# A change to a kernel

A Trainium2 kernel in raw Bass. Each change is traced through the code before it is run; then its result is given, and at the end why.

## The inputs

From the reference program:

~~~python
kernel_name = 'mk_flamingo_gated_d2_seqx_r2_84a324'
~~~

The reference program's inputs, by name, type and shape:

~~~text
x: float32 [8, 512, 512]
fside_BxSxS_0: float32 [8, 512, 512]
ctx_1024: float32 [8, 77, 512]
g_xattn: float32 [2]
g_ffn: float32 [2]
L0_xattn_Wq: float32 [512, 512]
L0_xattn_Wk: float32 [512, 512]
L0_xattn_Wv: float32 [512, 512]
L0_xattn_Wlq: float32 [512, 512]
L0_xattn_Wlk: float32 [512, 512]
L0_xattn_Wo: float32 [512, 512]
L0_xattn_bo: float32 [512]
L0_ffn_w1: float32 [2048, 512]
L0_ffn_conv_w: float32 [2048, 1, 3]
L0_ffn_conv_b: float32 [2048]
L0_ffn_w2: float32 [512, 2048]
L1_xattn_Wq: float32 [512, 512]
L1_xattn_bq: float32 [512]
L1_xattn_Wk: float32 [512, 512]
L1_xattn_bk: float32 [512]
L1_xattn_Wv: float32 [512, 512]
L1_xattn_bv: float32 [512]
L1_xattn_Wo: float32 [512, 512]
L1_xattn_bo: float32 [512]
L1_ffn_wf: float32 [512, 512]
L1_ffn_uf: float32 [512, 512]
L1_ffn_bf: float32 [512]
L1_ffn_wi: float32 [512, 512]
L1_ffn_ui: float32 [512, 512]
L1_ffn_bi: float32 [512]
L1_ffn_wc: float32 [512, 512]
L1_ffn_uc: float32 [512, 512]
L1_ffn_bc: float32 [512]
L1_ffn_wo: float32 [512, 512]
L1_ffn_uo: float32 [512, 512]
L1_ffn_bo: float32 [512]
L1_ffn_in_c: float32 [512]
~~~

## The kernel

This version passes the check below. Parts that the changes do not touch are left out, as marked.

~~~python
import concourse.bass as bass
from concourse import mybir
from contextlib import ExitStack
F32 = mybir.dt.float32
F32R = mybir.dt.float32r
BF16 = mybir.dt.bfloat16
FP16 = mybir.dt.float16
I8 = mybir.dt.int8
ALU = mybir.AluOpType
ACT = mybir.ActivationFunctionType
AX = mybir.AxisListType.X
P = 128
B = 8
S = 512
D = 512
T = S // P
C = D // P
H = 16
DH = D // H
HG = P // DH
G = 77
# ... lines 22 to 27 left out
def f32(ap):
    return ap.bitcast(F32)
class Steps:
    def __init__(self, sem, turn, per, base=0):
        self.sem, self.turn, self.per, self.base, self.done = sem, turn, per, base, 0
# ... lines 33 to 41 left out
def start_at_one(eng, *sems):
    for sem in sems:
        eng.sem_inc(sem, 1)
class Pass:
# ... lines 46 to 55 left out
    def sb(self, name, shape, dt=F32):
        return self.stack.enter_context(self.nc.sbuf_tensor(f"{self.name}_{name}", shape, dt))
    def ps(self, name, shape):
        return self.stack.enter_context(self.nc.psum_tensor(f"{self.name}_{name}", shape, F32))
    def sem(self, name):
        self.sems.append(self.nc.alloc_semaphore(f"{self.name}_{name}"))
        return self.sems[-1]
    def block(self):
# ... lines 64 to 66 left out
def split3(nc, out, lhs, rhs, ks):
    terms = [(0, 0), (0, 1), (1, 0)]
    for i, k in enumerate(ks):
        for j, (a, b) in enumerate(terms):
            last = nc.tensor.matmul(out, lhs(a, k), rhs(b, k), start=(i == 0 and j == 0),
                                    stop=(i == len(ks) - 1 and j == len(terms) - 1))
    return last
# ... lines 74 to 78 left out
class Weights:
# ... lines 80 to 83 left out
    def load(self, eng):
        for i, (dram, _, _) in enumerate(self.names):
            if i >= 2:
                eng.wait_ge(self.lo_done, i - 1)
            eng.dma_start(self.stages[i % 2], kxn(dram)).then_inc(self.loaded[i % 2], 16)
    def hi(self, act):
        for i, (_, hi, _) in enumerate(self.names):
            act.wait_ge(self.loaded[i % 2], 16 * (i // 2 + 1))
            act.activation(hi, self.stages[i % 2], ACT.Copy).then_inc(self.hi_done, 1)
    def lo(self, dve):
        for i, (_, hi, lo) in enumerate(self.names):
            dve.wait_ge(self.hi_done, i + 1)
            dve.tensor_tensor(lo, self.stages[i % 2], f32(hi), ALU.subtract).then_inc(self.lo_done, 1)
    def wait(self, eng, n=None):
        eng.wait_ge(self.lo_done, len(self.names) if n is None else n)
def context_pass(nc, ctx, Wlq, Wlk, Wk, Wv, bk, bv, wep_s, k1_s, v1_s):
    with Pass(nc, "ctx") as ps:
        W = {n: [ps.sb(f"{n}{h}", [P, C, D], F32R) for h in "hl"] for n in ("lq", "lk", "v")}
# ... lines 102 to 106 left out
        X = ps.sb("x", [G, D])
        XT = ps.sb("xt", [P, C, G])
        XTH = [ps.sb(f"xt{h}", [P, C, G], F32R) for h in "hl"]
# ... lines 110 to 118 left out
        s_x, s_store = ps.sem("x"), ps.sem("store")
        s_mm, s_act, s_dve = ps.sem("mm"), ps.sem("act"), ps.sem("dve")
        PE_N, ACT_N, DVE_N, STORE_N = 6, 9, 5, 48
# ... lines 122 to 124 left out
        block = ps.block()
        @block.sync
        def _(sp):
            start_at_one(sp, s_store)
            w.load(sp)
            sp.dma_start(WK[:], kxn(Wk)).then_inc(s_const, 16)
            sp.dma_start(BK[:], bk.rearrange("(c p) -> p c", p=P), allow_slow_non_contiguous=True).then_inc(s_const, 16)
            sp.dma_start(BV[:], bv.partition_broadcast(G)).then_inc(s_const, 16)
            def load_rows(b):
                sp.dma_start(X[:], ctx[bass.ds(b, 1), :, :].rearrange("o g d -> (o g) d")).then_inc(s_x, 16)
            def store(b):
                sp.wait_ge(s_act, 1 + b * ACT_N + ACT_N)
                sp.wait_ge(s_dve, 1 + b * DVE_N + DVE_N)
                sp.dma_start(wep_s[bass.ds(b, 1), :, :, :].rearrange("o p c n -> (o p) (c n)"),
                             E[:].rearrange("p c j e -> p (c j e)")).then_inc(s_store, 16)
                sp.dma_start(k1_s[bass.ds(b, 1), :, :].rearrange("o p n -> (o p) n"),
                             K[:].rearrange("p c g -> p (c g)")).then_inc(s_store, 16)
                sp.dma_start(v1_s[bass.ds(b, 1), :, :].rearrange("o p n -> (o p) n"), V[:]).then_inc(s_store, 16)
            load_rows(0)
            with sp.Fori(0, B - 1) as b:
                sp.wait_ge(s_mm, 1 + b * PE_N + 1)
                load_rows(b + 1)
                store(b)
            store(B - 1)
            sp.wait_ge(s_store, 1 + B * STORE_N)
        @block.gpsimd
        def _(pool):
            make_identity(pool, ident[:], s_ident)
            pool.memset(E[:], 0.0).then_inc(s_ident, 1)
        @block.tensor
        def _(pe):
# ... lines 156 to 186 left out
        def _(act):
            start_at_one(act, s_act)
            w.hi(act)
            act.wait_ge(s_const, 48)
            act.wait_ge(s_ident, 3)
            with act.Fori(0, B) as b:
                me = Steps(s_act, b, ACT_N, base=1)
                act.wait_ge(s_mm, 1 + b * PE_N + 1)
                me.inc(act.activation(XTH[0][:], xT_ps, ACT.Copy))
                me.inc(act.activation(XT[:], xT_ps, ACT.Copy))
                act.wait_ge(s_mm, 1 + b * PE_N + 2)
                me.inc(act.activation(RQ[:], bank[1][0:G, :], ACT.Copy))
                act.wait_ge(s_store, 1 + b * STORE_N)
                act.wait_ge(s_mm, 1 + b * PE_N + 5)
                for c in range(C):
                    me.inc(act.activation(K[:, c, :], k_ps[:, c, :], ACT.Identity, bias=BK[:, c:c + 1]))
                act.wait_ge(s_mm, 1 + b * PE_N + 6)
                for j in range(0, HG, 2):
                    rows = slice(DH * j, DH * j + DH)
                    me.inc(act.activation(E[rows, :, j, :], e_ps[rows, :, DH * j:DH * j + DH], ACT.Copy))
                me.end()
        @block.vector
        def _(dve):
            start_at_one(dve, s_dve)
            w.lo(dve)
            dve.wait_ge(s_const, 48)
            with dve.Fori(0, B) as b:
                me = Steps(s_dve, b, DVE_N, base=1)
                dve.wait_ge(s_act, 1 + b * ACT_N + 2)
                me.inc(dve.tensor_tensor(XTH[1][:], xT_ps, f32(XTH[0][:]), ALU.subtract))
                dve.wait_ge(s_mm, 1 + b * PE_N + 3)
                me.inc(dve.tensor_copy(RK[:], bank[2][0:G, :]))
                dve.wait_ge(s_mm, 1 + b * PE_N + 4)
                dve.wait_ge(s_store, 1 + b * STORE_N)
                me.inc(dve.tensor_tensor(V[:], bank[3][0:G, :], BV[:], ALU.add))
                dve.wait_ge(s_mm, 1 + b * PE_N + 6)
                for j in range(1, HG, 2):
                    rows = slice(DH * j, DH * j + DH)
                    me.inc(dve.tensor_copy(E[rows, :, j, :], e_ps[rows, :, DH * j:DH * j + DH]))
                me.end()
class LayerNorm:
    DVE_N = 3 * T + 1
    def __init__(self, ps, X, XN):
        self.X, self.XN = X, XN
# ... lines 231 to 242 left out
    def rows(self, dve, b, me):
        self.moments(dve, me)
        self.scale(dve, b, me)
# ... lines 246 to 263 left out
def attention_pass(nc, x, f, Wq, Wk, Wv, wep_s, o_s):
# ... lines 265 to 295 left out
    with Pass(nc, "att") as ps:
        W = {n: [ps.sb(f"w{n}{h}", [P, C, D], F32R) for h in "hl"] for n in "qkv"}
# ... lines 298 to 300 left out
        X = ps.sb("x", [P, T, D])
        F = ps.sb("f", [P, T, D])
        XT = [ps.sb(f"xt{h}", [P, C, S], F32R) for h in "hl"]
        FT = [ps.sb(f"ft{h}", [P, C, S], F32R) for h in "hl"]
        QF = [ps.sb(f"raw{i}", [P, S]) for i in range(2)]
        WR = ps.sb("wr", [P, C, P])
        QT = [[ps.sb(f"q{h}{i}", [P, S], F32R) for i in range(C)] for h in "hl"]
        KT = [[ps.sb(f"k{h}{i}", [P, S], F32R) for i in range(C)] for h in "hl"]
# ... lines 309 to 319 left out
        pj_ps = [ps.ps(f"pj{i}", [P, 512]) for i in range(2)]
        w = Weights(ps, [(Wq, W["q"][0][:], W["q"][1][:]), (Wk, W["k"][0][:], W["k"][1][:]),
                         (Wv, W["v"][0][:], W["v"][1][:])], [E[0][:], E[1][:]])
        ln = LayerNorm(ps, X, X)
        shift = ps.sb("shift", [P, T])
        ROWS_N = 2 * T + 2
# ... lines 326 to 328 left out
        s_x, s_f, s_store, s_dve = (ps.sem(n) for n in ("x", "f", "store", "dve"))
# ... lines 330 to 334 left out
        block = ps.block()
# ... lines 336 to 342 left out
        def heads(j):
# ... lines 344 to 356 left out
        def _(sp):
            def rows(a, b):
                return a[bass.ds(b, 1), :, :].rearrange("o (t p) d -> p (o t) d", p=P)
# ... lines 360 to 366 left out
            def store(b, c):
# ... lines 368 to 406 left out
        def _(pool):
            make_identity(pool, ident[:], s_ident)
            ln.pool_setup(pool)
            pool.memset(ones[:], 1.0).then_inc(s_ones, 1)
            pool.memset(f32(share[:]), 1.0).then_inc(s_ones, 1)
            for i in range(2):
                pool.memset(MX[i][:], 0.0).then_inc(s_ones, 1)
            ln.pool_power(pool, 0)
            def step(turn, i):
                n = turn * C + i
                if i == 3 and here(turn) < B - 2:
                    ln.pool_power(pool, turn + 2)
                pool.wait_ge(s_exp, n * T + 2)
                wait_some(pool, made["sum"], n)
                pool.tensor_tensor(ES[:], E[0][:], E[1][:], ALU.add).then_inc(s_sum, 1)
                for k in (2, 3):
                    pool.wait_ge(s_exp, n * T + k + 1)
                    pool.wait_ge(s_sum, n * 3 + k - 1)
                    pool.tensor_tensor(ES[:], ES[:], E[k][:], ALU.add).then_inc(s_sum, 1)
            clock(pool, step, lambda: ln.pool_power(pool, 1), lambda: None)
        @block.tensor
        def _(pe):
# ... lines 429 to 536 left out
        def _(act):
# ... lines 538 to 601 left out
        def _(dve):
# ... lines 603 to 687 left out
        last = pe.matmul(out[:, t * P:t * P + P], columns[:, t:t + 1].broadcast_to([P, P]), ident,
                         start=True, stop=True)
    return last
def quantised_ffn_pass(nc, x, o_s, gx, Wo, bo, g, w1, w2, conv_w, conv_b, x2_s):
    GROUPS = HT // HG
    PAIRS = HT // 2
    with Pass(nc, "ffn") as ps:
        W1 = ps.sb("w1", [P, C, HID], BF16)
        W2 = ps.sb("w2", [P, HT, D], BF16)
        WO = [ps.sb(f"wo{h}", [P, C, D], F32R) for h in "hl"]
# ... lines 698 to 702 left out
        BO = ps.sb("bo", [P, D], F32R)
        TG = ps.sb("tg", [P, 2])
# ... lines 705 to 713 left out
        X = ps.sb("x", [P, T, D])
        XM = ps.sb("xm", [P, T, D])
        XR = ps.sb("xr", [P, T, D])
        XN = ps.sb("xn", [P, T, D])
# ... lines 718 to 735 left out
        ln = LayerNorm(ps, X, XN)
# ... lines 737 to 740 left out
        s_x, s_o, s_store = ps.sem("x"), ps.sem("o"), ps.sem("store")
        s_ohi, s_olo, s_x1, s_xadd, s_rows, s_cols = (ps.sem(n) for n in ("ohi", "olo", "x1", "xadd", "rows", "cols"))
# ... lines 743 to 746 left out
        s_amT, s_scaled, s_quant, s_y, s_out = (ps.sem(n) for n in ("amT", "scaled", "quant", "y", "out"))
        ROWS_N = ln.DVE_N + 5 + T + 1
# ... lines 749 to 753 left out
        block = ps.block()
# ... lines 755 to 761 left out
        def _(sp):
# ... lines 763 to 786 left out
            def store(b):
# ... lines 788 to 808 left out
        def _(pool):
            make_identity(pool, ident[:], s_ident)
            pool.wait_ge(s_ident, 2)
            pool.tensor_copy(identb[:], ident[:]).then_inc(s_ident, 1)
            pool.memset(ones[:], 1.0).then_inc(s_ident, 1)
            pool.memset(AM[:, 0, :], 0.0).then_inc(s_ident, 1)
            pool.memset(less_round[:], -ROUND).then_inc(s_ident, 1)
            for i in range(2):
                pool.memset(HS[i][:, :, 0:1], 0.0).then_inc(s_ident, 1)
                pool.memset(HS[i][:, :, S + 1:S + 2], 0.0).then_inc(s_ident, 1)
            pool.memset(f32(pick[:]), 0.0).then_inc(s_ident, 1)
            pool.wait_ge(s_ident, 11)
            pool.memset(f32(pick[0:1, :]), 1.0).then_inc(s_ident, 1)
            pool.wait_ge(s_ident, 12)
            pool.memset(f32(pick[DH:DH + 1, :]), 1.0).then_inc(s_ident, 1)
            pool.wait_ge(s_ident, 13)
            ln.pool_setup(pool)
            with pool.Fori(0, B) as b:
                ln.pool_power(pool, b)
        @block.tensor
        def _(pe):
# ... lines 830 to 975 left out
        def _(act):
# ... lines 977 to 1027 left out
            def whole(b, group):
# ... lines 1029 to 1031 left out
                act.activation(SQ[:, HG * group:HG * group + HG, :], S8[group % 2][:], ACT.Copy).then_inc(s_quant, 1)
            def handed_on(b, back):
                if back:
                    if not known(b, 2):
                        act.wait_ge(s_store, (b - 1) * T * 16)
                    act.wait_ge(s_xm, b)
                    act.activation(XR[:], XM[:], ACT.Copy).then_inc(s_xr, 1)
                    act.wait_ge(s_xr, b)
                act.wait_ge(s_rows, (b + 1) * ROWS_N)
                act.activation(XM[:], X[:], ACT.Copy).then_inc(s_xm, 1)
# ... lines 1042 to 1072 left out
            act.wait_ge(s_store, (B - 1) * T * 16)
            act.wait_ge(s_xm, B)
            act.activation(XR[:], XM[:], ACT.Copy).then_inc(s_xr, 1)
# ... lines 1076 to 1078 left out
        def _(dve):
# ... lines 1080 to 1087 left out
            dve.tensor_reduce(diagonal[:], ident[:].rearrange("p (j q) -> p q j", j=HG), AX, ALU.add).then_inc(s_dg, 1)
# ... lines 1089 to 1092 left out
            def columns(me, A, R, Q, F, undone):
# ... lines 1094 to 1099 left out
            def row_tile(a, t, me):
                if t == 0:
                    dve.wait_ge(s_x, a * 16 + 16)
                dve.wait_ge(s_x1, a * T + t + 1)
                dve.scalar_tensor_tensor(X[:, t, :], (a_ps, b_ps)[t % 2][:], TGX[:, 0:1], X[:, t, :],
                                         ALU.mult, ALU.add).then_inc(s_xadd, 1)
# ... lines 1106 to 1149 left out
            dve.tensor_scalar(undo[:, 1:2], undo[:, 1:2], TG[:, 0:1], None, ALU.mult).then_inc(s_act0, 1)
            dve.wait_ge(s_act0, 2)
            dve.wait_ge(s_ternary, 4)
            def low_half(a):
                dve.wait_ge(s_ohi, a + 1)
                dve.tensor_tensor(OL[:], f32(OL[:]), f32(OH[:]), ALU.subtract).then_inc(s_olo, 1)
# ... lines 1156 to 1169 left out
            def fold(b):
# ... lines 1171 to 1175 left out
                dve.sem_inc(s_am, 1)
            def token_maxima(b):
# ... lines 1178 to 1181 left out
                if not known(b, 1):
                    dve.wait_ge(s_row2, b)
                    dve.wait_ge(s_out, b * T)
# ... lines 1185 to 1193 left out
            def out_rows(b, t, front):
# ... lines 1195 to 1198 left out
                dve.scalar_tensor_tensor(XR[:, t, :], (a_ps, b_ps)[bank][:], F2[:, t:t + 1], XR[:, t, :],
                                         ALU.mult, ALU.add).then_inc(s_out, 1)
            def turn(b, back, front, after):
                rows = Steps(s_rows, b + 1, ROWS_N)
# ... lines 1203 to 1262 left out
def context_attention_pass(nc, x2_s, g, Wq, bq, Wo, bo, k1_s, v1_s, x3_s):
# ... lines 1264 to 1293 left out
    with Pass(nc, "xat") as ps:
        W = {n: [ps.sb(f"w{n}{h}", [P, C, D], F32R) for h in "hl"] for n in "qo"}
        ident = ps.sb("ident", [P, P])
        BQ = ps.sb("bq", [P, C])
        BO = ps.sb("bo", [P, D])
        TG = ps.sb("tg", [P, 2])
        X = ps.sb("x", [P, T, D])
        XN = ps.sb("xn", [P, T, D])
        XR = ps.sb("xr", [P, T, D])
        XT = [ps.sb(f"xt{h}", [P, C, S], F32R) for h in "hl"]
        QT = ps.sb("qt", [P, C, S])
        AT = [ps.sb(f"at{h}", [P, C, S], F32R) for h in "hl"]
# ... lines 1306 to 1316 left out
        pj_ps = [ps.ps(f"pj{i}", [P, 512]) for i in range(2)]
        s_v4 = s_ps[:, :, 0:T * G].rearrange("p j (t g) -> p j t g", t=T)
        w = Weights(ps, [(Wq, W["q"][0][:], W["q"][1][:]), (Wo, W["o"][0][:], W["o"][1][:])], [XR[:], XN[:]])
        ln = LayerNorm(ps, X, XN)
        s_ident, s_cols, s_act0, s_pool = (ps.sem(n) for n in ("ident", "cols", "act0", "pool"))
        s_x, s_xr, s_v, s_store, s_dve = (ps.sem(n) for n in ("x", "xr", "v", "store", "dve"))
# ... lines 1323 to 1329 left out
        block = ps.block()
# ... lines 1331 to 1353 left out
        def _(sp):
            start_at_one(sp, s_store)
            sp.dma_start(BO[:], bo.partition_broadcast(P)).then_inc(s_cols, 16)
            sp.dma_start(TG[:], g.partition_broadcast(P)).then_inc(s_cols, 16)
            sp.dma_start(BQ[:], bq.rearrange("(c p) -> p c", p=P), allow_slow_non_contiguous=True).then_inc(s_cols, 16)
            def rows(a, b):
                return a[bass.ds(b, 1), :, :].rearrange("o (t p) d -> p (o t) d", p=P)
            def load_x(b):
                sp.dma_start(X[:], rows(x2_s, b)).then_inc(s_x, 16)
            def load_keys(b, half):
                sp.dma_start(K[:, 2 * half:2 * half + 2, :].rearrange("p c n -> p (c n)"),
                             k1_s[bass.ds(b, 1), :, 2 * G * half:2 * G * half + 2 * G]
                             .rearrange("o p n -> p (o n)")).then_inc(s_k[half], 16)
            def load_values(b):
                sp.dma_start(V[:].rearrange("r c j n -> r (c j n)"),
                             v1_s[bass.ds(b, 1), :, :].rearrange("o r n -> r (o n)")).then_inc(s_v, 16)
            def store(b):
                sp.wait_ge(taken["out"], b * T + T)
                sp.dma_start(rows(x3_s, b), XR[:]).then_inc(s_store, 16)
            def turn(b, first, last):
# ... lines 1374 to 1382 left out
                if not first:
                    store(b - 1)
                    sp.wait_ge(s_store, b * 16 + 1)
                    sp.dma_start(XR[:], rows(x2_s, b)).then_inc(s_xr, 16)
            load_x(0)
            w.load(sp)
# ... lines 1389 to 1391 left out
            sp.wait_ge(s_dve, ln.DVE_N)
            load_x(1)
            w.wait(sp)
            sp.dma_start(XR[:], rows(x2_s, 0)).then_inc(s_xr, 16)
            sp.wait_ge(s_dve, 2 * ln.DVE_N)
            load_x(2)
            turn(0, True, False)
            with sp.Fori(0, B - 3) as i:
                sp.wait_ge(s_dve, (i + 3) * ln.DVE_N)
# ... lines 1401 to 1404 left out
            store(B - 1)
            sp.wait_ge(s_store, B * 16 + 1)
        @block.gpsimd
        def _(pool):
            make_identity(pool, ident[:], s_ident)
            ln.pool_setup(pool)
            ln.pool_power(pool, 0)
            pool.wait_ge(s_act0, 1)
            pool.tensor_scalar(BO[:], BO[:], TG[:, 1:2], None, ALU.mult).then_inc(s_pool, 1)
            pool.wait_ge(s_pool, 1)
            def group(b, c):
                last = isinstance(b, int) and b >= B - 2
                i = quad(b, c)
                pool.wait_ge(s_rd, i + 1)
                wait_some(pool, s_pt, i * HG - HG)
                pool.tensor_tensor(PR[c % 2][:].rearrange("p j t g -> p (j t) g"), E[c % 2][:],
                                   RD[c % 2][:].unsqueeze(2).broadcast_to([P, HG * T, G]),
                                   ALU.mult).then_inc(s_nrm, 1)
                if c == 3:
                    pool.wait_ge(s_xr, b * 16 + 16)
                    pool.tensor_tensor(XR[:], XR[:], BO[:].unsqueeze(1).broadcast_to([P, T, D]),
                                       ALU.add).then_inc(s_bo, 1)
                if c == 2 and not last:
                    ln.pool_power(pool, b + 2)
            clock(pool, group, lambda: ln.pool_power(pool, 1), lambda: None)
        @block.tensor
        def _(pe):
            pe.wait_ge(s_ident, 2)
            w.wait(pe)
            def job(turn, task):
# ... lines 1435 to 1439 left out
                if kind == "x":
                    pe.wait_ge(s_dve, (b + 1) * ln.DVE_N)
                    for t in range(T):
                        last = pe.transpose(out[:, t * P:t * P + P], XN[:, t, i * P:i * P + P], ident[:])
                elif kind == "q":
                    pe.wait_ge(taken["x"], b * C + C)
                    last = split3(nc, out, lambda h, k: W["q"][h][:, k, i * P:i * P + P],
                                  lambda h, k: XT[h][:, k, :], range(C))
                elif kind == "out":
                    pe.wait_ge(taken["att"], b * C + C)
                    last = split3(nc, out, lambda h, k: AT[h][:, k, i * P:i * P + P],
# ... lines 1451 to 1458 left out
            def scores(b, c):
# ... lines 1460 to 1462 left out
                for t in range(T):
                    for j in range(HG):
                        rows = slice(DH * j, DH * j + DH)
                        last = pe.matmul(s_ps[:, j, t * G:t * G + G], QT[rows, c, t * P:t * P + P], K[rows, c, :],
# ... lines 1467 to 1475 left out
            def group(b, c):
                last = isinstance(b, int) and b == B - 1
# ... lines 1478 to 1499 left out
        @block.scalar
        def _(act):
            act.wait_ge(s_cols, 48)
            act.activation(TG[:], TG[:], ACT.Tanh).then_inc(s_act0, 1)
            w.hi(act)
            def job(turn, task):
# ... lines 1506 to 1510 left out
                if kind == "x":
                    wait_some(act, made["q"], b * C)
                    act.activation(XT[0][:, i, :], src, ACT.Copy).then_inc(s_xhi, 1)
                elif kind == "q":
                    if not (isinstance(b, int) and b == 0):
                        act.wait_ge(s_s, quad(b - 1, i) + 1)
                    act.activation(QT[:, i, :], src, ACT.Identity, bias=BQ[:, i:i + 1]).then_inc(taken["q"], 1)
                else:
                    wait_some(act, made["out"], b * C)
                    act.activation(AT[0][:, i, :], src, ACT.Copy).then_inc(s_ahi, 1)
            def taken_out(b, d, j):
                act.wait_ge(s_pt, b * H + HG * d + j + 1)
                wait_some(act, made["att"], quad(b, d) - 1)
                act.activation(PT[d % 2][j][:], pt_ps[j % 2][0:G, :], ACT.Copy).then_inc(s_pte, 1)
# ... lines 1525 to 1549 left out
        @block.vector
        def _(dve):
            w.lo(dve)
            dve.wait_ge(s_act0, 1)
            dve.wait_ge(s_x, 16)
            ln.rows(dve, 0, Steps(s_dve, 0, ln.DVE_N))
            def job(turn, task):
                kind, i, b = task
                src = bank(turn, task)
                if kind == "out":
                    dve.wait_ge(s_bo, b + 1)
                    dve.wait_ge(made["out"], b * C + i + 1)
                    dve.scalar_tensor_tensor(XR[:, i, :], src, TG[:, 1:2], XR[:, i, :],
                                             ALU.mult, ALU.add).then_inc(taken["out"], 1)
                elif kind != "q":
                    halves, high = {"x": (XT, s_xhi), "att": (AT, s_ahi)}[kind]
# ... lines 1566 to 1568 left out
            def minus_max(b, c):
# ... lines 1570 to 1574 left out
                dve.tensor_tensor(SM[c % 2][:], s_v4, MX[c % 2][:].unsqueeze(3).broadcast_to([P, HG, T, G]),
                                  ALU.add).then_inc(s_sub, 1)
            def sums(b, c):
# ... lines 1578 to 1580 left out
                dve.tensor_reduce(SU[c % 2][:], E[c % 2][:], AX, ALU.add).then_inc(s_sum, 1)
                dve.wait_ge(s_sum, i + 1)
                dve.reciprocal(RD[c % 2][:], SU[c % 2][:]).then_inc(s_rd, 1)
            def normalise(b, part, first=False):
                me = Steps(s_dve, b, ln.DVE_N)
                if part == 0:
                    dve.wait_ge(s_x, b * 16 + 16)
# ... lines 1588 to 1592 left out
            def group(b, c):
                last = isinstance(b, int) and b >= B - 2
# ... lines 1595 to 1606 left out
                    job(-1, task)
                for part in range(2):
                    normalise(1, part)
            def late():
# ... lines 1611 to 1621 stand in the diff
        C0 = ps.sb("c0", [P, C])
        CC = ps.sb("cc", [P, C, 2], F32R)
        ones = ps.sb("ones", [2, 2])
        BO = ps.sb("bo", [P, D])
        X = ps.sb("x", [P, T, D])
        XN = ps.sb("xn", [P, T, D])
        XT = [ps.sb(f"xt{h}", [P, C, S], F32R) for h in "hl"]
        C2 = ps.sb("c2", [P, C, S])
        CH = [ps.sb(f"c{h}", [P, C, S], F32R) for h in "hl"]
        GA = ps.sb("ga", [P, 5, S])
# ... lines 1632 to 1661 stand in the diff
            dve.scalar_tensor_tensor(names[i][1][1][:], whole_stages[stage_of(i)], names[i][2],
                                     f32(names[i][1][0][:]), ALU.mult, ALU.subtract).then_inc(s_wlo, 1)
        @block.sync
        def _(sp):
            start_at_one(sp, s_store)
            def rows(a, b):
                return a[bass.ds(b, 1), :, :].rearrange("o (t p) d -> p (o t) d", p=P)
            sp.dma_start(X[:], rows(x3_s, 0)).then_inc(s_x, 16)
            load(sp, 0)
            load(sp, 1)
            sp.dma_start(C0[:], in_c.rearrange("(c p) -> p c", p=P), allow_slow_non_contiguous=True).then_inc(s_cols, 16)
            for n in range(3):
# ... lines 1674 to 1693 stand in the diff
            pool.memset(ones[:], 1.0).then_inc(s_ident, 1)
            ln.pool_setup(pool)
            with pool.Fori(0, B) as b:
                ln.pool_power(pool, b)
        @block.tensor
        def _(pe):
# ... lines 1700 to 1724 stand in the diff
                    for i, (a, c) in enumerate(((0, 0), (0, 1), (1, 0))):
                        last = pe.matmul(g_ps[m % 2][n][:], W[n][a][:, k, m * P:m * P + P],
                                         R[c][:, k, :], start=(part == 0 and k == 0 and i == 0),
                                         stop=((part == 1 or alone) and k == C - 1 and i == 2))
                return last
# ... lines 1730 to 1737 stand in the diff
                        for half in range(2):
                            last = pe.matmul(pj_ps[n % 2][0:2, :], CC[:, k, :], WU[n][half][:, k, :],
                                             start=(k == 0 and half == 0), stop=(k == C - 1 and half == 1))
                    last.then_inc(s_u0, 1)
                pe.wait_ge(s_u0row, 3)
                for n in range(3):
                    for m in range(C):
                        last = pe.matmul(pj_ps[1][:, n * C + m:n * C + m + 1], U0[n][:, m * P:m * P + P],
# ... lines 1746 to 1765 stand in the diff
                        gate_part(m, n, 0, False)
                    if m == 0:
                        pe.wait_ge(s_clo, b * C)
                    for n in range(3):
# ... lines 1770 to 1774 left out
            with pe.Fori(0, B - 2) as i:
# ... lines 1776 to 1778 left out
            pe.wait_ge(s_wlo, NW)
            for t in range(T):
                if t >= 2:
                    pe.wait_ge(s_ycd, t - 1)
                split3(nc, pj_ps[t % 2][:], lambda h, k: CH[h][:, k, t * P:t * P + P],
                       lambda h, k: WX[0][h][:, k, :], range(C)).then_inc(s_yc, 1)
        def state_high(act, turn, c):
            act.wait_ge(s_c2, turn * C + c + 1)
# ... lines 1787 to 1796 stand in the diff
            rows_high(0)
            act.wait_ge(s_cols, 80)
            act.activation(CC[:, :, 0], C0[:], ACT.Copy, scale=2.0).then_inc(s_cc, 1)
# ... lines 1800 to 1810 stand in the diff
                        rows_high(b + 1)
                    for n in range(3):
                        act.wait_ge(s_g, b * 12 + 3 * m + n + 1)
                        if m == 0:
                            act.wait_ge(s_c2, b * C + C)
                        else:
                            act.wait_ge(s_c2, b * C + C + m)
                        bias = B0[:, n, m:m + 1] if isinstance(b, int) and b == 0 else BG[n][:, m:m + 1]
                        act.activation(GT[n], g_ps[m % 2][n][:], ACT.Tanh, bias=bias,
                                       scale=0.5 if n < 2 else 1.0).then_inc(s_gt, 1)
# ... lines 1821 to 1841 stand in the diff
        @block.vector
        def _(dve):
            first = Steps(s_dve, 0, ln.DVE_N)
            dve.wait_ge(s_x, 16)
            ln.rows(dve, 0, first)
            def rows_low(a):
                for c in range(C):
                    dve.wait_ge(s_hi, a * C + c + 1)
                    dve.tensor_tensor(XT[1][:, c, :], pj_ps[c % 2][:], f32(XT[0][:, c, :]),
                                      ALU.subtract).then_inc(s_lo, 1)
            low_half(dve, 0)
            low_half(dve, 1)
# ... lines 1854 to 1862 stand in the diff
            dve.wait_ge(s_act0, 2)
            dve.wait_ge(s_u0col, 1)
            for n in range(3):
                last = dve.scalar_tensor_tensor(B0[:, n, :], pj_ps[1][:, n * C:n * C + C], 0.5 if n < 2 else 1.0,
                                                BG[n][:], ALU.mult, ALU.add)
            last.then_inc(s_b0, 1)
            def turn(b, more):
                me = Steps(s_dve, b + 1, ln.DVE_N)
                for m in range(C):
                    if more and m == 1:
# ... lines 1873 to 1879 stand in the diff
                    dve.wait_ge(s_gt, 1 + b * 12 + 3 * m + 1)
                    dve.scalar_tensor_tensor(A1, GT[0], 1.0, C2[:, m, :], ALU.add, ALU.mult).then_inc(s_fc, 1)
                    dve.wait_ge(s_gt, 1 + b * 12 + 3 * m + 3)
                    dve.scalar_tensor_tensor(A2, GT[1], 1.0, GT[2], ALU.add, ALU.mult).then_inc(s_ig, 1)
                    dve.wait_ge(s_ig, b * C + m + 1)
                    dve.wait_ge(s_fc, b * C + m + 1)
                    dve.scalar_tensor_tensor(C2[:, m, :], A1, 0.5, A2, ALU.mult, ALU.add).then_inc(s_c2, 1)
                for c in range(C):
                    state_low(dve, b + 1, c)
                if more:
# ... lines 1890 to 1932 stand in the diff
                        act.dma_start(rows(out, i, r - 1), X[r - 1][:]).then_inc(s_store[r - 1], 16)
            for r in range(RING):
# ... lines 1935 to 1948 stand in the diff
    def scratch(name, shape):
        return nc.dram_tensor(name, shape, F32).ap()
# ... lines 1951 to 1957 stand in the diff
                   routers, heads)
    quantised_ffn_pass(nc, I["x"], heads, I["g_xattn"], I["L0_xattn_Wo"], I["L0_xattn_bo"], I["g_ffn"],
# ... lines 1960 to 1969 stand in the diff
def kernel(**inputs):
    import numpy as _np
    import concourse.bacc as _bacc
# ... lines 1973 to 1984 left out
~~~

## The check

Each version is built for the chip and then run in the instruction-level simulator with its race detector on. The run must end, and the outputs must be finite and agree with the reference within bounds. A version can fail by a data race, a semaphore race, a deadlock, NaN or inf, wrong values, a read of memory that it has not written, or a refusal by the build. The simulator fills memory that was never written with NaN and refuses most reads of bytes that still belong to an earlier tile. The race detector takes semaphore waits and drains, with what follows from them, as order. Queue order serves between TensorE's matmuls and transposes, except in the row-tile case below; on another engine it does not order a compute instruction's write after an earlier compute instruction's read, whatever the distance. It also counts as data races, when nothing orders them, two engines on one PSUM bank and 32-partition quadrant, reads included; two matmuls from different row tiles of one tiling mode into one bank and quadrant; and two Pool instructions in which different Q7 cores both read or both write the same 16 partitions, the cores being counted from each operand's start partition. A wait on an engine's compute instruction covers its earlier compute instructions. Most reads of SBUF or PSUM bytes last written under another tensor's name are refused, padding included.

## Change 1, to the kernel above

~~~diff
--- before.py
+++ after.py
@@ -1611,11 +1611,10 @@
                 for task in LATE:
                     job(B, task)
             clock(dve, group, ahead, late)
-def recurrence_pass(nc, x3_s, gates, wo, uo, bo, in_c, z_s, YC):
+def recurrence_pass(nc, x3_s, gates, wo, uo, bo, in_c, xt_s, WO, YC):
     with Pass(nc, "rec") as ps:
         WX = [[ps.sb(f"wx{n}{h}", [P, C, D], F32R) for h in "hl"] for n in range(3)]
         WU = [[ps.sb(f"wu{n}{h}", [P, C, D], F32R) for h in "hl"] for n in range(3)]
-        WO = [ps.sb(f"wo{h}", [P, C, D], F32R) for h in "hl"]
         ident = ps.sb("ident", [P, P])
         BG = [ps.sb(f"bg{n}", [P, C]) for n in range(3)]
         B0 = ps.sb("b0", [P, 3, C])
@@ -1632,30 +1631,30 @@
         GT = [GA[:, n, :] for n in range(3)]
         A1 = GA[:, 3, :]
         A2 = GA[:, 4, :]
-        Z = ps.sb("z", [P, T, D])
-        U0 = [Z[0:2, n, :] for n in range(3)]
+        U0T = ps.sb("u0", [2, 3, S])
+        U0 = [U0T[:, n, :] for n in range(3)]
         g_ps = [[ps.ps(f"g{n}{i}", [P, 512]) for n in range(3)] for i in range(2)]
         pj_ps = [ps.ps(f"pj{i}", [P, 512]) for i in range(2)]
         s_ident, s_cols, s_act0, s_dve0 = (ps.sem(n) for n in ("ident", "cols", "act0", "dve0"))
         ln = LayerNorm(ps, X, XN)
-        s_wl = [ps.sem(f"wl{i}") for i in range(3)]
+        s_wl = [ps.sem(f"wl{i}") for i in range(4)]
         s_whi, s_wlo = ps.sem("whi"), ps.sem("wlo")
-        s_x, s_store, s_dve, s_pj, s_hi, s_lo, s_z = (
-            ps.sem(n) for n in ("x", "store", "dve", "pj", "hi", "lo", "z"))
+        s_x, s_store, s_dve, s_pj, s_hi, s_lo = (
+            ps.sem(n) for n in ("x", "store", "dve", "pj", "hi", "lo"))
         s_g, s_gt, s_fc, s_ig, s_c2, s_chi, s_clo = (ps.sem(n) for n in ("g", "gt", "fc", "ig", "c2", "chi", "clo"))
         s_yc, s_ycd = ps.sem("yc"), ps.sem("ycd")
         s_cc, s_u0, s_u0row, s_u0col, s_b0 = (ps.sem(n) for n in ("cc", "u0", "u0row", "u0col", "b0"))
-        names = [(wo, WO, 1.0)] + [(gates[n][0], WX[n], 1.0) for n in range(3)] + \
-                [(gates[n][1], WU[n], 0.5) for n in range(3)] + [(uo, WX[0], 0.5)]
-        NW = len(names)
-        whole_stages = [GA[:, 0:C, :], C2[:], XN[:]]
+        names = [(gates[n][0], WX[n], 1.0) for n in range(3)] + \
+                [(gates[n][1], WU[n], 0.5) for n in range(3)] + [(wo, WO, 1.0), (uo, WX[0], 0.5)]
+        NW, NG = len(names), 6
+        whole_stages = [GA[:, 0:C, :], C2[:], X[:], XN[:]]
         block = ps.block()
         def stage_of(i):
-            return 2 if i == NW - 1 else i % 2
+            return i % 2 if i < NG else i - NG + 2
         def load(eng, i):
             eng.dma_start(whole_stages[stage_of(i)], kxn(names[i][0])).then_inc(s_wl[stage_of(i)], 16)
         def high_half(act, i):
-            act.wait_ge(s_wl[stage_of(i)], 16 if i == NW - 1 else 16 * (i // 2 + 1))
+            act.wait_ge(s_wl[stage_of(i)], 16 if i >= NG else 16 * (i // 2 + 1))
             act.activation(names[i][1][0][:], whole_stages[stage_of(i)], ACT.Copy, scale=names[i][2]).then_inc(s_whi, 1)
         def low_half(dve, i):
             dve.wait_ge(s_whi, i + 1)
@@ -1674,20 +1673,24 @@
                 sp.dma_start(BG[n][:], gates[n][2].rearrange("(c p) -> p c", p=P),
                              allow_slow_non_contiguous=True).then_inc(s_cols, 16)
             sp.dma_start(BO[:], bo.partition_broadcast(P)).then_inc(s_cols, 16)
-            for i in range(2, NW - 1):
+            for i in range(2, NG):
                 sp.wait_ge(s_wlo, i - 1)
                 load(sp, i)
             def store(b):
-                sp.wait_ge(s_z, 1 + b * T + T)
-                sp.dma_start(rows(z_s, b), Z[:]).then_inc(s_store, 16)
+                sp.wait_ge(s_lo, b * C + C)
+                for h in range(2):
+                    sp.dma_start(xt_s[h][bass.ds(b, 1), :, :].rearrange("o p n -> (o p) n"),
+                                 f32(XT[h][:]).rearrange("p c n -> p (c n)")).then_inc(s_store, 16)
             with sp.Fori(0, B - 1) as b:
                 sp.wait_ge(s_dve, (b + 1) * ln.DVE_N)
                 sp.dma_start(X[:], rows(x3_s, b + 1)).then_inc(s_x, 16)
                 store(b)
-            sp.wait_ge(s_pj, (B - 1) * 2 * C + C)
-            load(sp, NW - 1)
+            sp.wait_ge(s_dve, B * ln.DVE_N)
+            load(sp, NG)
+            sp.wait_ge(s_pj, B * C)
+            load(sp, NG + 1)
             store(B - 1)
-            sp.wait_ge(s_store, 1 + B * 16)
+            sp.wait_ge(s_store, 1 + B * 32)
         @block.gpsimd
         def _(pool):
             make_identity(pool, ident[:], s_ident)
@@ -1700,25 +1703,15 @@
             pe.wait_ge(s_ident, 3)
             def transposed_rows(a, c):
                 pe.wait_ge(s_dve, (a + 1) * ln.DVE_N)
-                if c < 2:
-                    pe.wait_ge(s_z, 1 + a * T)
-                    if isinstance(a, int) and a == 1:
-                        pe.wait_ge(s_b0, 1)
-                else:
+                if c == 0 and isinstance(a, int) and a == 1:
+                    pe.wait_ge(s_b0, 1)
+                if c >= 2 or not isinstance(a, int) or a:
                     pe.wait_ge(s_lo, a * C + c - 1)
                 for t in range(T):
                     last = pe.transpose(pj_ps[c % 2][:, t * P:t * P + P], XN[:, t, c * P:c * P + P], ident[:])
                 last.then_inc(s_pj, 1)
             for c in range(C):
                 transposed_rows(0, c)
-            def rows_out(b):
-                for t in range(T):
-                    if t == 0:
-                        pe.wait_ge(s_lo, b * C + C)
-                    if t >= 2:
-                        pe.wait_ge(s_z, 1 + b * T + t - 1)
-                    split3(nc, pj_ps[t % 2][:], lambda h, k: XT[h][:, k, t * P:t * P + P],
-                           lambda h, k: WO[h][:, k, :], range(C)).then_inc(s_pj, 1)
             def gate_part(m, n, part, alone):
                 W, R = ((WX, XT), (WU, CH))[part]
                 for k in range(C):
@@ -1730,8 +1723,8 @@
             def first_state():
                 pe.wait_ge(s_cc, 2)
                 for n in range(3):
-                    pe.wait_ge(s_wlo, 5 + n)
-                    pe.wait_ge(s_z, 1 + T)
+                    pe.wait_ge(s_wlo, 4 + n)
+                    pe.wait_ge(s_lo, C)
                     if n == 2:
                         pe.wait_ge(s_u0row, 1)
                     for k in range(C):
@@ -1746,20 +1739,19 @@
                                          ones[:, 0:1], start=True, stop=True)
                 last.then_inc(s_u0col, 1)
             def first_turn():
-                pe.wait_ge(s_wlo, 1)
-                rows_out(0)
+                pe.wait_ge(s_lo, C)
                 for m in range(C):
                     pe.wait_ge(s_gt, 1 + (3 * m - 3 if m >= 2 else 0))
                     for n in range(3):
                         if m == 0:
-                            pe.wait_ge(s_wlo, 2 + n)
+                            pe.wait_ge(s_wlo, 1 + n)
                         gate_part(m, n, 0, True).then_inc(s_g, 1)
                     if m == 1:
                         first_state()
                 for c in range(C):
                     transposed_rows(1, c)
             def turn(b, more):
-                rows_out(b)
+                pe.wait_ge(s_lo, b * C + C)
                 for m in range(C):
                     pe.wait_ge(s_gt, 1 + b * 12 + (3 * m - 3 if m >= 2 else 0))
                     for n in range(3):
@@ -1787,10 +1779,12 @@
             act.activation(CH[0][:, c, :], C2[:, c, :], ACT.Copy).then_inc(s_chi, 1)
         @block.scalar
         def _(act):
-            start_at_one(act, s_z, s_gt)
+            start_at_one(act, s_gt)
             def rows_high(a):
+                if not isinstance(a, int) or a:
+                    act.wait_ge(s_store, 1 + a * 32)
                 for c in range(C):
-                    act.wait_ge(s_pj, a * 2 * C + c + 1)
+                    act.wait_ge(s_pj, a * C + c + 1)
                     act.activation(XT[0][:, c, :], pj_ps[c % 2][:], ACT.Copy).then_inc(s_hi, 1)
             high_half(act, 0)
             high_half(act, 1)
@@ -1800,11 +1794,6 @@
             for n in range(2):
                 act.mul(BG[n][:], BG[n][:], 0.5).then_inc(s_act0, 1)
             high_half(act, 2)
-            def rows_z(b):
-                act.wait_ge(s_store, 1 + b * 16)
-                for t in range(T):
-                    act.wait_ge(s_pj, b * 2 * C + C + t + 1)
-                    act.activation(Z[:, t, :], pj_ps[t % 2][:], ACT.Copy).then_inc(s_z, 1)
             def gates_and_state(b, more):
                 for m in range(C):
                     if m == C - 1 and more:
@@ -1821,21 +1810,18 @@
                 for c in range(C):
                     act.wait_ge(s_g, b * 12 + 12)
                     state_high(act, b + 1, c)
-            rows_z(0)
-            for i in range(3, NW - 1):
+            for i in range(3, NG):
                 high_half(act, i)
-            act.wait_ge(s_store, 17)
             for n in range(3):
                 act.wait_ge(s_u0, n + 1)
                 act.activation(U0[n], pj_ps[n % 2][0:2, :], ACT.Copy).then_inc(s_u0row, 1)
             act.wait_ge(s_b0, 1)
             gates_and_state(0, True)
             with act.Fori(0, B - 2) as i:
-                rows_z(i + 1)
                 gates_and_state(i + 1, True)
-            rows_z(B - 1)
+            high_half(act, NG)
             gates_and_state(B - 1, False)
-            high_half(act, NW - 1)
+            high_half(act, NG + 1)
         def state_low(dve, turn, c):
             dve.wait_ge(s_chi, turn * C + c + 1 - C)
             dve.tensor_tensor(CH[1][:, c, :], C2[:, c, :], f32(CH[0][:, c, :]), ALU.subtract).then_inc(s_clo, 1)
@@ -1854,9 +1840,9 @@
             rows_low(0)
             dve.wait_ge(s_cc, 1)
             dve.scalar_tensor_tensor(CC[:, :, 1], C0[:], 2.0, f32(CC[:, :, 0]), ALU.mult, ALU.subtract).then_inc(s_cc, 1)
-            for i in range(2, NW - 1):
+            for i in range(2, NG):
                 low_half(dve, i)
-            dve.wait_ge(s_wlo, NW - 1)
+            dve.wait_ge(s_wlo, NG)
             for c in range(C):
                 dve.tensor_scalar(C2[:, c, :], C0[:, c:c + 1].broadcast_to([P, S]), 2.0, None,
                                   ALU.mult).then_inc(s_c2, 1)
@@ -1873,7 +1859,7 @@
                         dve.wait_ge(s_x, (b + 2) * 16)
                         ln.moments(dve, me)
                     if more and m == 2:
-                        dve.wait_ge(s_pj, b * 2 * C + C)
+                        dve.wait_ge(s_pj, b * C + C)
                         ln.scale(dve, b + 1, me)
                     if more and m == 3:
                         rows_low(b + 1)
@@ -1890,43 +1876,63 @@
                     me.end()
             with dve.Fori(0, B - 1) as b:
                 turn(b, True)
+            low_half(dve, NG)
             turn(B - 1, False)
-            low_half(dve, NW - 1)
+            low_half(dve, NG + 1)
             for t in range(T):
                 dve.wait_ge(s_yc, t + 1)
                 dve.tensor_tensor(YC[:, t, :], pj_ps[t % 2][:], BO[:], ALU.add).then_inc(s_ycd, 1)
             dve.wait_ge(s_ycd, T)
-def output_pass(nc, x3_s, z_s, g, YC, out):
+def output_pass(nc, x3_s, xt_s, g, WO, YC, out):
     RING = 4
     with Pass(nc, "out") as ps:
         TG = ps.sb("tg", [P, 2])
         X = [ps.sb(f"x{i}", [P, T, D]) for i in range(RING)]
+        XT = [[ps.sb(f"xt{h}{i}", [P, C, S], F32R) for h in "hl"] for i in range(RING)]
         Z = [ps.sb(f"z{i}", [P, T, D]) for i in range(RING)]
+        z_ps = [ps.ps(f"zp{i}", [P, T, 512]) for i in range(2)]
         s_tg, s_tanh = ps.sem("tg"), ps.sem("tanh_g")
         s_load = [ps.sem(f"load{i}") for i in range(RING)]
+        s_rows = [ps.sem(f"rows{i}") for i in range(RING)]
         s_store = [ps.sem(f"store{i}") for i in range(RING)]
-        s_add, s_th, s_out = ps.sem("add"), ps.sem("th"), ps.sem("out")
+        s_z, s_add, s_th, s_out = ps.sem("z"), ps.sem("add"), ps.sem("th"), ps.sem("out")
         TURNS = B // RING
+        ADDED = 2
         def rows(a, i, r):
             return a[bass.ds(i * RING + r, 1), :, :].rearrange("o (t p) d -> p (o t) d", p=P)
         block = ps.block()
         @block.sync
         def _(sp):
-            sp.dma_start(TG[:], g.partition_broadcast(P)).then_inc(s_tg, 16)
             with sp.Fori(0, TURNS) as i:
                 for r in range(RING):
+                    sp.wait_ge(s_z, i * RING + r + 1)
+                    for h in range(2):
+                        sp.dma_start(f32(XT[r][h][:]).rearrange("p c n -> p (c n)"),
+                                     xt_s[h][bass.ds(i * RING + r, 1), :, :].rearrange("o p n -> (o p) n")
+                                     ).then_inc(s_load[r], 16)
                     sp.wait_ge(s_store[r], 1 + i * 16)
-                    sp.dma_start(X[r][:], rows(x3_s, i, r)).then_inc(s_load[r], 16)
-                    sp.dma_start(Z[r][:], rows(z_s, i, r)).then_inc(s_load[r], 16)
+                    sp.dma_start(X[r][:], rows(x3_s, i, r)).then_inc(s_rows[r], 16)
+        @block.tensor
+        def _(pe):
+            pe.sem_inc(s_z, RING)
+            with pe.Fori(0, TURNS) as i:
+                for r in range(RING):
+                    pe.wait_ge(s_load[r], i * 32 + 32)
+                    pe.wait_ge(s_add, i * RING + r - 1 + ADDED)
+                    for t in range(T):
+                        last = split3(nc, z_ps[r % 2][:, t, :], lambda h, k: XT[r][h][:, k, t * P:t * P + P],
+                                      lambda h, k: WO[h][:, k, :], range(C))
+                    last.then_inc(s_z, 1)
         @block.scalar
         def _(act):
             start_at_one(act, *s_store)
+            act.dma_start(TG[:], g.partition_broadcast(P)).then_inc(s_tg, 16)
             act.wait_ge(s_tg, 16)
             act.activation(TG[:], TG[:], ACT.Tanh).then_inc(s_tanh, 1)
             with act.Fori(0, TURNS) as i:
                 for r in range(RING + 1):
                     if r < RING:
-                        act.wait_ge(s_add, i * RING + r + 1)
+                        act.wait_ge(s_add, i * RING + r + 1 + ADDED)
                         act.activation(Z[r][:], Z[r][:], ACT.Tanh).then_inc(s_th, 1)
                     if r:
                         act.wait_ge(s_out, i * RING + r)
@@ -1935,14 +1941,16 @@
                 act.wait_ge(s_store[r], 1 + TURNS * 16)
         @block.vector
         def _(dve):
+            dve.sem_inc(s_add, ADDED)
             dve.wait_ge(s_tanh, 1)
             with dve.Fori(0, TURNS) as i:
                 for r in range(RING + 1):
                     if r < RING:
-                        dve.wait_ge(s_load[r], i * 32 + 32)
-                        dve.tensor_tensor(Z[r][:], Z[r][:], YC, ALU.add).then_inc(s_add, 1)
+                        dve.wait_ge(s_z, i * RING + r + 1 + RING)
+                        dve.tensor_tensor(Z[r][:], z_ps[r % 2][:], YC, ALU.add).then_inc(s_add, 1)
                     if r:
                         dve.wait_ge(s_th, i * RING + r)
+                        dve.wait_ge(s_rows[r - 1], i * 16 + 16)
                         dve.scalar_tensor_tensor(X[r - 1][:], Z[r - 1][:], TG[:, 1:2], X[r - 1][:],
                                                  ALU.mult, ALU.add).then_inc(s_out, 1)
 def build(nc, I, out):
@@ -1951,7 +1959,8 @@
     routers = scratch("routers", (B, P, C, P))
     context_keys = scratch("context_keys", (B, P, C * G))
     context_values = scratch("context_values", (B, G, D))
-    heads, x2, x3, z = (scratch(n, (B, S, D)) for n in ("heads", "x2", "x3", "z"))
+    heads, x2, x3 = (scratch(n, (B, S, D)) for n in ("heads", "x2", "x3"))
+    columns = [scratch(f"columns_{h}", (B, P, C * S)) for h in "hl"]
     context_pass(nc, I["ctx_1024"], I["L0_xattn_Wlq"], I["L0_xattn_Wlk"], I["L1_xattn_Wk"],
                  I["L1_xattn_Wv"], I["L1_xattn_bk"], I["L1_xattn_bv"], routers, context_keys, context_values)
     attention_pass(nc, I["x"], I["fside_BxSxS_0"], I["L0_xattn_Wq"], I["L0_xattn_Wk"], I["L0_xattn_Wv"],
@@ -1960,10 +1969,12 @@
                        I["L0_ffn_w1"], I["L0_ffn_w2"], I["L0_ffn_conv_w"], I["L0_ffn_conv_b"], x2)
     context_attention_pass(nc, x2, I["g_xattn"], I["L1_xattn_Wq"], I["L1_xattn_bq"], I["L1_xattn_Wo"],
                            I["L1_xattn_bo"], context_keys, context_values, x3)
-    with nc.sbuf_tensor("final_state_part", [P, T, D], F32) as YC:
+    with ExitStack() as kept:
+        YC = kept.enter_context(nc.sbuf_tensor("final_state_part", [P, T, D], F32))
+        WO = [kept.enter_context(nc.sbuf_tensor(f"out_weights_{h}", [P, C, D], F32R)) for h in "hl"]
         recurrence_pass(nc, x3, [(I["L1_ffn_w" + n], I["L1_ffn_u" + n], I["L1_ffn_b" + n]) for n in "fic"],
-                        I["L1_ffn_wo"], I["L1_ffn_uo"], I["L1_ffn_bo"], I["L1_ffn_in_c"], z, YC[:])
-        output_pass(nc, x3, z, I["g_ffn"], YC[:], out)
+                        I["L1_ffn_wo"], I["L1_ffn_uo"], I["L1_ffn_bo"], I["L1_ffn_in_c"], columns, WO, YC[:])
+        output_pass(nc, x3, columns, I["g_ffn"], WO, YC[:], out)
 _TRANSPOSED = ("L0_ffn_w1", "L0_ffn_w2", "L1_xattn_Wq", "L1_xattn_Wk", "L1_xattn_Wv", "L1_xattn_Wo",
                "L1_ffn_wf", "L1_ffn_uf", "L1_ffn_wi", "L1_ffn_ui", "L1_ffn_wc", "L1_ffn_uc",
                "L1_ffn_wo", "L1_ffn_uo")
~~~

### Trace

1. Hunks in order.
- Recurrence head: `WO` becomes an argument, `z_s` becomes `xt_s`.
- `Z` (8 KiB per partition) becomes `U0T` [2,3,S] (6 KiB). `s_wl` grows to 4 and `s_z` goes. `names` is reordered with wo at index 6 and uo at 7. `NG` = 6, and `X` joins the stages.
- sync: `store` now writes both `XT` halves, 32 per turn. Two late weight loads go into `X` and `XN`.
- tensor: `rows_out` removed; `transposed_rows` waits on `s_lo`; the `s_wlo` numbers shift.
- scalar: `rows_z` removed; `rows_high` waits on `s_store`; wo's high half comes before the last turn.
- vector: limits `NG`; `s_pj` counted as `b * C + C`; wo's low half placed before `turn(B - 1, False)`.
- Output pass: new `XT` ring, `z_ps` (2 × 4 banks), `s_rows`, `s_z`, `ADDED`, and a tensor engine body.
- Build: `columns` in DRAM; `YC` and `WO` kept over both passes.

2. Space. In the recurrence `WO` only moves outward, and Z to U0T saves 2 KiB. The output pass holds X 32 + XT 64 + Z 32 + WO 16 + YC 8 = 152 KiB plus a small TG, far below about 208. PSUM: `z_ps` is 2 × 8 KiB = 16 KiB, exactly the eight banks.

3. Weight numbering. The gate weights are 0..2, so `pe.wait_ge(s_wlo, 1 + n)` is right. The u weights are 3..5, so `4 + n` is right. Stages for i < 6 alternate GA and C2, and `16 * (i // 2 + 1)` gives 16, 16, 32, 32, 48, 48. The refill wait `s_wlo >= i - 1` frees stage i-2. Index 6 takes `X` on `s_wl[2]`, index 7 takes `XN` on `s_wl[3]`, each at 16. C2 is overwritten only after `dve.wait_ge(s_wlo, NG)`, which covers all six.

4. Are `pj_ps` banks reused too early without `s_z`? For a=0, c=0,1 are first uses; c=2 waits `s_lo >= 1` and c=3 waits 2. For a=1, c=0 waits `s_lo >= 3`, which is row 0's c=2, the last of row 0's readers of bank 0; c=1 waits 4. A middle row, a=4, c=0 waits 15 = 3·4+3, again the last bank 0 reader. The scalar engine's reads precede through `s_hi`. Row 1 also follows `first_state`, and `s_b0` closes the vector read of `pj_ps[1]`, itself after `s_u0row` 3 and `s_u0col`. `first_state` waits `s_lo >= C` before its first write. The closing `s_yc` products come after the last turn's `s_lo >= 32`.

5. `s_pj` now counts four per row. `rows_high(a)` waits `a * C + c + 1`, which for a=7 goes up to 32. `ln.scale` for row b+1 waits `b * C + C`, all transposes of row b, before `XN` is rewritten.

6. Can `XT` be overwritten while its store DMA reads? `rows_high(1)` waits `s_store >= 33`: start value 1 plus both stores of row 0. The vector writes to `XT[1]` wait on `s_hi`, which follows. Can row a's own increments satisfy the wait for row a? No: `store(a)` needs `s_lo >= a*C + C`, produced after `rows_high(a)`. The gate products of the printed first turn precede the transposes in the tensor stream, and `rows_high` waits on those. For later turns the tail of the tensor `turn` is left out; the printed lines do not settle its placement, and the diff leaves it unchanged.

7. Does the new store wait close a cycle? `store(0)` needs `s_dve >= N` and `s_lo >= 4`, both reached before turn 0's gates. `store(6)` needs `s_lo >= 28`, from turn 5. `rows_high(7)` in turn 6 then waits 225 = 1 + 7·32, which store(6) brings. No producer of these waits on `rows_high(7)`.

8. Late loads. `load(sp, NG)` follows `s_dve >= 8N`, so the last LayerNorm read of X is done. `load(sp, NG + 1)` follows `s_pj >= 32`, so `XN` has been transposed for the last time. The scalar engine reaches `high_half(act, NG)` after turn 6 and the vector engine reaches `low_half(dve, NG)` after its turn 6. The sync loads wait on nothing from turn 7. uo's write to `WX[0]` still follows the last turn's `s_g >= 96`. The tensor engine's `s_wlo >= NW` holds back the closing products.

9. `U0T` is written by the scalar engine for all three n and read after `s_u0row >= 3`, under one name. The removed `act.wait_ge(s_store, 17)` guarded Z only, which no longer exists.

10. Are the DMA operands legal? The store and the load use `f32(...)` on the SBUF side, and `columns` in DRAM is F32, so neither casts. The Trainium skill's DMA page says casting is tied to GpSimd and that a float32r destination always casts; the bitcast avoids that. The bits were rounded in the recurrence and return unchanged.

11. Output `XT` slots. With `s_z` starting at 4, turn n loads at `s_z >= n + 1`: n=0..3 immediately, n=4 at 5, when product 0 has finished. `s_load[r]` gets two DMAs per trip and the next pair follows the tensor engine's use, so 32 and 64 are unambiguous.

12. `z_ps`. The tensor engine waits `s_add >= n + 1`; with start 2, n=2 waits 3, the add of turn 0. The vector engine waits `s_z >= n + 5`, product n. Each product stays in its own bank, and the add reads four banks; the Trainium skill's advanced details state that one instruction may read several PSUM banks. It has one PSUM input, with `YC` in SBUF.

13. Is `Z[r]` rewritten by the vector engine before its own earlier `scalar_tensor_tensor` read has finished? Z's load formerly carried this order through `s_store`; that load is gone. For n=4 the vector engine has waited `s_th >= 4`, and tanh 3 follows the scalar engine's `s_out` wait of 2, so reads 0 and 1 are done: this covers n=4 and n=5. For n=6 the wait `s_th >= 5` precedes; tanh 4 follows `s_out >= 4`, which covers reads 2 and 3, and n=7 likewise. The order therefore survives by way of the scalar engine.

14. `X[r]` reload still follows `s_store[r]`, and the final combine now waits on `s_rows[r - 1]`. At trip 1 sync loads `XT[0]` before waiting for the store, so product 4 is not held up. The store of turn 0 needs only work of trip 0. No cycle appears. `TG` moves to the scalar queue with its wait kept.

15. Weighing. The riskiest new access is the vector write to `Z[r]` in the second trip, which lost the load that ordered it; `act.wait_ge(s_out, i * RING + r)` before later tanhs, with the vector wait on `s_th`, closes it. The `XT` overwrite is closed by `act.wait_ge(s_store, 1 + a * 32)`. Arithmetic and halves are the same as before. No fault was found, so the forecast is that the version passes, with a little doubt left for the omitted lines.

Verdict before the run: it passes the check (chance of passing: 85 in 100).

### Result

The version passed the check. It also gave the right result on a Trainium2 chip.

## Why change 1 passed

A near version failed with a data race:

~~~text
RaceCondition: Single-core race (core 0)
WRITE(out_z0) without proper synchronization with prior op READ(out_z0) which is DVE instruction #1706, but this WRITE is only synchronized with DVE instructions through #1704.
[cut]
~~~

From that version to this one:

~~~diff
--- before.py
+++ after.py
@@ -1890,5 +1890,5 @@
         X = [ps.sb(f"x{i}", [P, T, D]) for i in range(RING)]
         XT = [[ps.sb(f"xt{h}{i}", [P, C, S], F32R) for h in "hl"] for i in range(RING)]
-        Z = [ps.sb(f"z{i}", [P, T, D]) for i in range(2)]
+        Z = [ps.sb(f"z{i}", [P, T, D]) for i in range(RING)]
         z_ps = [ps.ps(f"zp{i}", [P, T, 512]) for i in range(2)]
         s_tg, s_tanh = ps.sem("tg"), ps.sem("tanh_g")
@@ -1934,5 +1934,5 @@
                     if r < RING:
                         act.wait_ge(s_add, i * RING + r + 1 + ADDED)
-                        act.activation(Z[r % 2][:], Z[r % 2][:], ACT.Tanh).then_inc(s_th, 1)
+                        act.activation(Z[r][:], Z[r][:], ACT.Tanh).then_inc(s_th, 1)
                     if r:
                         act.wait_ge(s_out, i * RING + r)
@@ -1948,9 +1948,9 @@
                     if r < RING:
                         dve.wait_ge(s_z, i * RING + r + 1 + RING)
-                        dve.tensor_tensor(Z[r % 2][:], z_ps[r % 2][:], YC, ALU.add).then_inc(s_add, 1)
+                        dve.tensor_tensor(Z[r][:], z_ps[r % 2][:], YC, ALU.add).then_inc(s_add, 1)
                     if r:
                         dve.wait_ge(s_th, i * RING + r)
                         dve.wait_ge(s_rows[r - 1], i * 16 + 16)
-                        dve.scalar_tensor_tensor(X[r - 1][:], Z[(r - 1) % 2][:], TG[:, 1:2], X[r - 1][:],
+                        dve.scalar_tensor_tensor(X[r - 1][:], Z[r - 1][:], TG[:, 1:2], X[r - 1][:],
                                                  ALU.mult, ALU.add).then_inc(s_out, 1)
 def build(nc, I, out):
~~~

The weak place is `dve.tensor_tensor(Z[r][:], z_ps[r % 2][:], YC, ALU.add)`. It rewrites a slot that an earlier vector `scalar_tensor_tensor` read, and the check's stated rule is that queue order does not order a write after an earlier read there.

With four slots, add 4 rewrites what combine 0 read. Before it the vector engine waits `s_th` 4. Tanh 3 comes after the scalar engine's `act.wait_ge(s_out, i * RING + r)` at 2, so combines 0 and 1 are done, which covers adds 4 and 5. Adds 6 and 7 follow `s_th` 5, and tanh 4 follows `s_out` 4.

With two slots, `Z[r % 2]` lets add 2 rewrite `out_z0` directly behind combine 0. By then the vector engine's latest waits on `s_th` and `s_z` are 1 and 7; its `s_rows[0]` wait covers only a load. The latter implies `s_add` 3, which is add 0. Neither reaches combine 0.

The message fits: the write is ordered only through #1704 while the read is #1706. Likely these are add 0 and combine 0, with add 1 between; the message does not name them so.

The trace in hindsight. The forecast was right. Step 13 decided it: it asked whether the lost `Z` load left the rewrite unordered and closed that with `s_th` 4 over `s_out` 2 for adds 4 and 5, and `s_th` 5 over `s_out` 4 for adds 6 and 7. Recounted, these hold. Also recounted: 152 KiB, `s_store` 225, `s_lo` 15 and 28, `s_pj` 32, `s_g` 96. Step 6 rested partly on the left-out tail of the tensor `turn`; the pass shows that the simulator found no race on `XT` there.

To carry over. When a change removes the load that ordered reuse of a ring slot, or shortens the ring, check for each rewrite which semaphore wait proves the same engine's last read of that slot finished: here a path through another engine needed four slots, and two were too few.
